# A change to a kernel

A Trainium2 kernel in Tile for eight cores. Each change is traced through the code before it is run; then its result is given, and at the end why.

## The kernel

This version passes the check below. Parts that the changes do not touch are left out, as marked.

~~~python
import numpy as np
import ml_dtypes
import concourse.bass as bass
import concourse.tile as tile
from concourse import mybir
F32 = mybir.dt.float32
BF = mybir.dt.bfloat16
FH = mybir.dt.float16
I32 = mybir.dt.int32
ALU = mybir.AluOpType
ACT = mybir.ActivationFunctionType
AX = mybir.AxisListType
P = 128
NTOK = 2048
CAUSAL = 2.0 ** 40
STEEP = 2.0 ** 60
WEDGE = 2.0 ** -12
L_MIN = 1.0e-28
L_MAX = 1.0e28
def input_shard_spec():
    return {
        "L0_attn_hidden_states": ("core_a", None, None),
        "L0_c": ("core_a", None),
    }
# ... lines 25 to 37 stand in the diff
    return np.repeat(tri * 1e-30, P, axis=0).astype(np.float32)
def kernel(tc, ins, outs):
    nc = tc.nc
    V, S, G, T, SY = nc.vector, nc.scalar, nc.gpsimd, nc.tensor, nc.sync
    out = outs[0]
    mk_dram = nc.inline_tensor(_const_masks(), name="cst_mk")
    sel_dram = nc.inline_tensor(_const_sel(), name="cst_sel")
    tri_dram = nc.inline_tensor(_const_tri(), name="cst_tri")
    with (
        tc.tile_pool(name="sb", bufs=1) as sb,
        tc.tile_pool(name="wk", bufs=2) as wk,
        tc.tile_pool(name="ps", bufs=1, space=bass.MemoryType.PSUM) as ps,
    ):
        def st(name, shape, dt=F32):
            return sb.tile(shape, dt, name=name)
        NB = {"S": 3, "D": 2, "c": 2, "m": 1}
        def pt(tag, shape=(P, 512), dt=F32):
            return ps.tile(list(shape), dt, tag=tag, name="ps_" + tag, bufs=NB[tag])
        x_sb = st("x_sb", [P, 4, 4, P], BF)
# ... lines 57 to 90 stand in the diff
        SY.dma_start(out=bofq[:, 0, :], in_=ins["L0_attn_bo"][:].partition_broadcast(P))
        SY.dma_start(out=bofq[:, 1, :], in_=ins["L0_attn_bfq"][:].partition_broadcast(P))
        rw = st("rw", [16, P], BF)
        SY.dma_start(out=rw[:], in_=ins["L0_ffn_router_w"][:, :])
        ebias = st("ebias", [P, 16], BF)
        SY.dma_start(out=ebias[:], in_=ins["L0_ffn_bias"][:].partition_broadcast(P))
        tri = st("tri", [P, 16])
        SY.dma_start(out=tri[:], in_=tri_dram[:])
        gw = st("gw", [P, 18, P], BF)
        uw = st("uw", [P, 18, P], BF)
        dw = st("dw", [P, 18, P], BF)
        SY.dma_start(out=gw[:, 16:18, :], in_=ins["L0_ffn_sh_gate_w"][:].rearrange("d (e f) -> d e f", e=2))
        SY.dma_start(out=uw[:, 16:18, :], in_=ins["L0_ffn_sh_up_w"][:].rearrange("d (e f) -> d e f", e=2))
        SY.dma_start(out=dw[:, 16:18, :], in_=ins["L0_ffn_sh_down_w"][:].rearrange("(e f) d -> f e d", e=2))
# ... lines 105 to 156 stand in the diff
            for r in range(4):
                T.transpose(tp[:, r], x_sb[:, s, r], ident)
# ... lines 159 to 185 stand in the diff
        mw = pt("m")
        T.matmul(mw[:, 0:2], lhsT=onesN[:], rhs=w32[:], start=True, stop=True)
        modA = pt("c")
        for i in range(2):
            T.matmul(modA[:, 0:384], lhsT=cs2[:, i:i + 1].broadcast_to([P, P]), rhs=wmod[:, 0:384], start=i == 0,
# ... lines 191 to 213 stand in the diff
        sm = st("sm", [P, 16])
# ... lines 215 to 363 stand in the diff
        BT = st("BT", [P, P + 1])
# ... lines 365 to 370 stand in the diff
            mod_g = modA[:, 2 * P:4 * P].rearrange("p (k d) -> p k d", k=2)
            S.activation(out=gab[:], in_=mod_g, func=ACT.Abs, scale=2.0)
# ... lines 373 to 453 stand in the diff
                if s <= 2 * h:
                    g += [(s, (0, 1), 0, 256), (s, (2, 3), 0, 256)]
                else:
                    g += [(s, (0, 1, 2, 3), P, P)]
            return g
        def scores(h, grp):
            s, rr, q0, w = grp
            n = len(rr)
            qs_ = slice(256 * h + q0, 256 * h + q0 + w)
            diag = s >= 2 * h
            dp = pt("D", (P, n, w))
            for k, r in enumerate(rr):
                T.matmul(dp[:, k], lhsT=fkT[:, s], rhs=fqz[:, r, qs_], start=k == 0,
                         stop=(k == n - 1 and not diag), skip_group_check=True)
            if diag:
                T.matmul(dp[:, :, 0:P], lhsT=ident, rhs=cmask[:, rr[0]:rr[-1] + 1], start=False, stop=True,
                         skip_group_check=True)
            sp = pt("S", (P, n, w))
            for k, r in enumerate(rr):
                T.matmul(sp[:, k], lhsT=xT[:, s, r], rhs=GT[:, qs_], start=k == 0, stop=False, skip_group_check=True)
            return dp, sp
        def wedge(h, grp):
            s, rr, q0, w = grp
            n = len(rr)
            qs_ = slice(256 * h + q0, 256 * h + q0 + w)
            m1 = wk.tile([P, n, w], BF, tag="m1", name="m1", bufs=3)
            m2 = wk.tile([P, n, w], BF, tag="m2", name="m2", bufs=3)
            for k, r in enumerate(rr):
                t = 4 * s + r
                E = G if k % 2 == 1 else V
                E.tensor_scalar(out=m1[:, k], in0=ab[:, 0, qs_], scalar1=F[:, t, 3:4], scalar2=STEEP,
                                op0=ALU.is_gt, op1=ALU.mult)
            for k, r in enumerate(rr):
                t = 4 * s + r
                V.scalar_tensor_tensor(out=m2[:, k], in0=ab[:, 1, qs_], scalar=F[:, t, 4:5], in1=m1[:, k],
                                       op0=ALU.is_lt, op1=ALU.mult)
            return m2
# ... lines 491 to 497 stand in the diff
            T.matmul(sp[:], lhsT=negI[:], rhs=rl_[:], start=False, stop=True, skip_group_check=True)
        def weights(grp, sp):
            s, rr, q0, w = grp
            ex = wk.tile([P, len(rr), w], BF, tag="ex", name="ex", bufs=3)
            for k, r in enumerate(rr):
                S.activation(out=ex[:, k], in_=sp[:, k], func=ACT.Exp, scale=ms[:, 4 * s + r, 1:2])
            return ex
        def values(grp, ex, ctx, first, last):
            s, rr, q0, w = grp
            for k, r in enumerate(rr):
# ... lines 508 to 510 left out
        def advance(gen, n=1):
            for _ in range(n):
                if gen is not None:
                    next(gen, None)
        x1 = st("x1", [P, 4, P])
        lsum = st("lsum", [P, 4])
        h2T = st("h2T", [P, 512], FH)
# ... lines 518 to 520 left out
        def post(h):
            sl = slice(2 * h, 2 * h + 2)
            cols = slice(256 * h, 256 * h + 256)
            def tt(name, shape, dt=F32):
                return wk.tile(shape, dt, name=name, tag=name, bufs=2)
            ap = pt("m", (P, 2, P + 1))
# ... lines 527 to 529 left out
            yield
            rl = tt("rl2", [P, 2])
            V.reciprocal(out=rl[:], in_=ap[:, :, P])
            for i in range(2):
                V.scalar_tensor_tensor(out=x1[:, 2 * h + i], in0=ap[:, i, 0:P], scalar=rl[:, i:i + 1],
                                       in1=xc[:, 2 * h + i], op0=ALU.mult, op1=ALU.add)
            G.tensor_copy(out=lsum[:, sl], in_=rl[:])
# ... lines 537 to 544 left out
            G.tensor_tensor(out=rs2[:], in0=rs2[:], in1=half4[:, 0:2], op=ALU.pow)
            xh2 = tt("xh2", [P, 2, P], FH)
            for i in range(2):
                V.tensor_scalar(out=xh2[:, i], in0=x1[:, 2 * h + i], scalar1=mv2[:, i, 0:1], scalar2=rs2[:, i:i + 1],
                                op0=ALU.subtract, op1=ALU.mult)
            yield
            yield
            yield
            tp2 = pt("m", (P, 2, P), FH)
            for i in range(2):
                T.transpose(tp2[:, i], xh2[:, i], ident_h[:])
            V.tensor_scalar(out=h2T[:, cols], in0=tp2[:].rearrange("p s i -> p (s i)"), scalar1=cb1_c[:],
                            scalar2=sb_c, op0=ALU.mult, op1=ALU.add)
            yield
            mr = pt("m", (P, 2, 16))
            for i in range(2):
                c0 = 256 * h + P * i
                T.matmul(mr[:, i], lhsT=h2T[:, c0:c0 + P], rhs=rwT[:], start=True, stop=True)
            sc = tt("sc", [P, 2, 16])
            S.activation(out=sc[:], in_=mr[:], func=ACT.Tanh, scale=0.5)
            yield
            V.tensor_scalar(out=sc[:], in0=sc[:], scalar1=0.5, scalar2=0.5, op0=ALU.mult, op1=ALU.add)
            ss = tt("ss", [P, 2, 16])
            V.tensor_tensor(out=ss[:], in0=sc[:], in1=ebias[:].unsqueeze(1).broadcast_to([P, 2, 16]), op=ALU.add)
# ... lines 569 to 581 left out
            yield
# ... lines 583 to 585 left out
            V.tensor_tensor(out=g4, in0=gv.unsqueeze(2).broadcast_to([P, 2, 4, 4]),
                            in1=gv.unsqueeze(3).broadcast_to([P, 2, 4, 4]), op=ALU.subtract)
            V.tensor_tensor(out=gt[:], in0=gt[:], in1=tri[:].unsqueeze(1).broadcast_to([P, 2, 16]), op=ALU.add)
            V.tensor_scalar(out=gt[:], in0=gt[:], scalar1=0.0, scalar2=None, op0=ALU.is_gt)
            rk = tt("rk", [P, 8])
            V.tensor_reduce(out=rk[:], in_=gt[:].rearrange("p s (a b) -> p (s a) b", a=4), axis=AX.X, op=ALU.add)
            gm = tt("gm", [P, 8])
            V.tensor_scalar(out=gm[:], in0=rk[:], scalar1=1.5, scalar2=None, op0=ALU.is_lt)
            yield
            mk = tt("mk", [P, 2, 16])
            V.scalar_tensor_tensor(out=mk[:].rearrange("p s (g k) -> p (s g) k", k=4),
                                   in0=ss[:].rearrange("p s (g k) -> p (s g) k", k=4), scalar=1.0,
                                   in1=gm[:].unsqueeze(2).broadcast_to([P, 8, 4]), op0=ALU.add, op1=ALU.mult)
# ... lines 599 to 607 left out
            yield
            tw = tt("tw", [P, 2])
            V.tensor_reduce(out=tw[:], in_=gsel[:], axis=AX.X, op=ALU.add)
            V.tensor_scalar(out=tw[:], in0=tw[:], scalar1=1e-20, scalar2=None, op0=ALU.add)
            V.reciprocal(out=tw[:], in_=tw[:])
            cmb = tt("cmb", [P, 2, 16], BF)
            V.scalar_tensor_tensor(out=cmb[:], in0=gsel[:], scalar=2.5, in1=tw[:].unsqueeze(2).broadcast_to([P, 2, 16]),
                                   op0=ALU.mult, op1=ALU.mult)
            yield
            tpc = pt("m", (16, 2, P), BF)
            for i in range(2):
                T.transpose(tpc[:, i], cmb[:, i], ident)
            V.tensor_copy(out=cmT[:, cols], in_=tpc[:].rearrange("e s i -> e (s i)"))
            SY.dma_start(out=scr[h], in_=cmT[:, cols])
            for q in range(2):
                SY.dma_start(out=cbc[:, h, 8 * q:8 * q + 8, :].rearrange("p e t -> p (e t)"),
# ... lines 624 to 628 left out
        def up_half(n):
            h, k = units[n]
            tsl = slice(256 * h, 256 * h + 256)
            hp = pt("S", (P, 2, 256))
            up = pt("D", (P, 2, 256))
            for j in range(2):
                T.matmul(hp[:, j], lhsT=gw[:, 2 * k + j], rhs=h2T[:, tsl], start=True, stop=True)
            for j in range(2):
                T.matmul(up[:, j], lhsT=uw[:, 2 * k + j], rhs=h2T[:, tsl], start=True, stop=True)
            sl_ = wk.tile([P, 2, 256], BF, tag="sl", name="sl", bufs=3)
            S.activation(out=sl_[:], in_=hp[:], func=ACT.Silu)
# ... lines 640 to 651 stand in the diff
            h, k = units[n]
            if k == 8:
                yps[h] = pt("c", (P, 2, P))
            yp = yps[h]
            g = hid.pop(n)
            for j in range(2):
                for i in range(2):
                    T.matmul(yp[:, i], lhsT=g[:, j, P * i:P * i + P], rhs=dw[:, 2 * k + j],
                             start=(k == 8 and j == 0 and i == 0), stop=(k == 7 and j == 1),
                             skip_group_check=True)
            if k == 7:
                yg = wk.tile([P, 2, P], F32, tag="yg", name="yg", bufs=2)
                V.tensor_tensor(out=yg[:], in0=yp[:], in1=gb_r.unsqueeze(1).broadcast_to([P, 2, P]), op=ALU.mult)
                V.tensor_tensor(out=mine[:, 2 * h:2 * h + 2], in0=yg[:], in1=x1[:, 2 * h:2 * h + 2], op=ALU.add)
        every = [st("every%d" % q, [P, 8, P], BF) for q in range(4)]
        ov = out.rearrange("a (s p c) d -> p a s c d", s=4, p=P)
        def exchange(h):
            ev = [every[2 * h], every[2 * h + 1]]
            with tc.collective(replica_groups=[list(range(8))], shared_outs=[e[:] for e in ev], sems=1) as col:
                (recv,) = col.sems
                inc = 0
                for i in range(2):
                    inc += col.remote_dma_broadcast_einops(ev[i][:], mine[:, 2 * h + i], remote_sem=recv,
                                                           repeat="R p d -> S p R d")
# ... lines 676 to 683 stand in the diff
        ctx, dps, sps, m2s, exs = {}, {}, {}, {}, {}
        posts = None
        side = None
        def attention_step(i):
            nonlocal posts
            if 0 <= i - 3 < NG:
                h, g = seq[i - 3]
                first = i - 3 in (0, nA)
                last = i - 3 in (nA - 1, NG - 1)
                if first:
                    ctx[h] = pt("c", (P, 256))
                values(g, exs.pop(i - 3), ctx[h], first, last)
            if i < NG:
                h, g = seq[i]
                dps[i], sps[i] = scores(h, g)
                m2s[i] = wedge(h, g)
            if 0 <= i - 1 < NG:
                rl_ = distance(seq[i - 1][1], dps.pop(i - 1))
                penal(sps[i - 1], rl_, m2s.pop(i - 1))
            if 0 <= i - 2 < NG:
                exs[i - 2] = weights(seq[i - 2][1], sps.pop(i - 2))
# ... lines 705 to 736 stand in the diff
~~~

## The check

Each version is built for the chip and then run in the instruction-level simulator with its race detector on. The run must end, and the outputs must be finite and agree with the reference within bounds. A version can fail by a data race, a semaphore race, a deadlock, NaN or inf, wrong values, a read of memory that it has not written, or a refusal by the build. The simulator fills memory that was never written with NaN and refuses most reads of bytes that still belong to an earlier tile. Tile gives a tile its slot at its first write; tiles of one tag take their slots in the order in which the code first writes them, while other ready work may be reordered; a deadlock over slots is found when the kernel is built.

## Change 1, to the kernel above

~~~diff
--- before.py
+++ after.py
@@ -25,13 +25,13 @@
 def _const_masks():
     p = np.arange(P)
     diff = p[:, None] - p[None, :]
-    incl = np.where(diff > 0, CAUSAL, 0.0)
-    strict = np.where(diff >= 0, CAUSAL, 0.0)
+    incl = np.where(diff > 0, -0.5 * CAUSAL, 0.0)
+    strict = np.where(diff >= 0, -0.5 * CAUSAL, 0.0)
     return np.concatenate([incl] * 4 + [strict] * 3, axis=1).astype(ml_dtypes.bfloat16)
 def _const_sel():
     sel = np.zeros((P, 2, P), np.float32)
     for i in range(2):
-        sel[[10 + i, 12 + i, 14 + i], i, :] = 1.0
+        sel[[3 + i, 8 + i, 10 + i], i, :] = 1.0
     return sel.reshape(P, 2 * P).astype(ml_dtypes.bfloat16)
 def _const_tri():
     tri = (np.arange(4)[:, None] > np.arange(4)[None, :]).astype(np.float32).reshape(1, 16)
@@ -57,34 +57,30 @@
         xv = ins["L0_attn_hidden_states"][:].rearrange("b (s p r) d -> (b p) s r d", s=4, p=P)
         c_col = st("c_col", [P, 1], BF)
         wmod = st("wmod", [P, 6 * P], BF)
+        tq = st("tq", [P, 2], BF)
+        SY.dma_start(out=x_sb[:, 0], in_=xv[:, 0])
         SY.dma_start(out=c_col[:], in_=ins["L0_c"][:].rearrange("a d -> d a"))
-        SY.dma_start(out=x_sb[:, 0:2], in_=xv[:, 0:2])
+        SY.dma_start(out=x_sb[:, 1], in_=xv[:, 1])
         SY.dma_start(out=wmod[:], in_=ins["L0_wmod"][:, :])
         SY.dma_start(out=x_sb[:, 2:4], in_=xv[:, 2:4])
+        SY.dma_start(out=tq[:], in_=ins["L0_attn_Wtq"][:].rearrange("q d -> d q"))
         Wq = st("Wq", [P, P], BF)
         Wk = st("Wk", [P, P], BF)
         Wv = st("Wv", [P, P], BF)
         Wo = st("Wo", [P, P], BF)
-        tq = st("tq", [P, 2], BF)
         bcol = st("bcol", [P, 2], BF)
-        ident_t = st("ident_t", [P, P], BF)
-        ident = ident_t[:]
-        G.memset(ident_t[:], 0.0)
-        G.affine_select(out=ident_t[:], in_=ident_t[:], pattern=[[-1, P]], base=0, channel_multiplier=1,
-                        compare_op=ALU.not_equal, fill=1.0)
-        G.dma_start(out=tq[:], in_=ins["L0_attn_Wtq"][:].rearrange("q d -> d q"))
-        G.dma_start(out=Wk[:], in_=ins["L0_attn_Wk"][:, :])
-        G.dma_start(out=Wq[:], in_=ins["L0_attn_Wq"][:, :])
-        G.dma_start(out=bcol[:, 0:1], in_=ins["L0_attn_bq"][:].unsqueeze(1))
+        SY.dma_start(out=Wq[:], in_=ins["L0_attn_Wq"][:, :])
+        SY.dma_start(out=Wk[:], in_=ins["L0_attn_Wk"][:, :])
+        sel = st("sel", [P, 2, P], BF)
+        SY.dma_start(out=sel[:].rearrange("p k q -> p (k q)"), in_=sel_dram[:])
+        SY.dma_start(out=bcol[:, 0:1], in_=ins["L0_attn_bq"][:].unsqueeze(1))
         mtab = st("mtab", [P, 7, P], BF)
         SY.dma_start(out=mtab[:].rearrange("p k q -> p (k q)"), in_=mk_dram[:])
-        sel = st("sel", [P, 2, P], BF)
-        SY.dma_start(out=sel[:].rearrange("p k q -> p (k q)"), in_=sel_dram[:])
-        SY.dma_start(out=Wv[:], in_=ins["L0_attn_Wv"][:, :])
-        SY.dma_start(out=Wo[:], in_=ins["L0_attn_Wo"][:, :])
-        SY.dma_start(out=bcol[:, 1:2], in_=ins["L0_attn_bv"][:].unsqueeze(1))
         btq = st("btq", [P, 2], BF)
         SY.dma_start(out=btq[:], in_=ins["L0_attn_btq"][:].partition_broadcast(P))
+        SY.dma_start(out=Wo[:], in_=ins["L0_attn_Wo"][:, :])
+        SY.dma_start(out=Wv[:], in_=ins["L0_attn_Wv"][:, :])
+        SY.dma_start(out=bcol[:, 1:2], in_=ins["L0_attn_bv"][:].unsqueeze(1))
         wf_rows = st("wf_rows", [2, P], BF)
         SY.dma_start(out=wf_rows[:], in_=ins["L0_attn_Wfq"][:].rearrange("d q -> q d"))
         bofq = st("bofq", [P, 2, P], BF)
@@ -105,52 +101,70 @@
         SY.dma_start(out=gw[:, 0:16, :], in_=ins["L0_ffn_gate_w"][:].rearrange("e d f -> d e f"))
         SY.dma_start(out=uw[:, 0:16, :], in_=ins["L0_ffn_up_w"][:].rearrange("e d f -> d e f"))
         SY.dma_start(out=dw[:, 0:16, :], in_=ins["L0_ffn_down_w"][:].rearrange("e f d -> f e d"))
-        onesN = st("onesN", [P, P])
-        G.memset(onesN[:], 1.0 / NTOK)
-        fq = st("fq", [P, 4, 32], BF)
-        G.memset(fq[:], 0.0)
-        G.memset(fq[:, :, 2:3], 1.0)
-        G.memset(fq[:, :, 7:8], 1.0)
-        fk = st("fk", [P, 16, 32], BF)
-        G.memset(fk[:], 0.0)
-        G.memset(fk[:, :, 8:10], 1.0)
-        half4 = st("half4", [P, 4])
-        G.memset(half4[:], -0.5)
-        ones1 = st("ones1", [1, P])
-        G.memset(ones1[:], 1.0)
-        xf = x_sb[:].rearrange("p s r d -> p (s r) d")
-        z0 = st("z0", [P, 16, P], FH)
-        z = st("z", [P, 16, P], FH)
-        for s in range(2):
-            ts_ = slice(4 * s, 4 * s + 4)
-            G.tensor_tensor(out=z0[:, ts_], in0=xf[:, ts_],
-                            in1=xf[:, ts_, P - 1:P].broadcast_to([P, 4, P]), op=ALU.subtract)
-        fqz = st("fqz", [P, 4, 512], BF)
-        G.memset(fqz[:], 0.0)
-        order = {mybir.EngineType.PE, mybir.EngineType.Activation, mybir.EngineType.DVE}
-        prologue = tc.manual_schedule(engines=order)
-        prologue.__enter__()
+        order = {mybir.EngineType.PE, mybir.EngineType.Activation, mybir.EngineType.DVE, mybir.EngineType.Pool}
+        manual = tc.manual_schedule(engines=order)
+        manual.__enter__()
         cc = V.partition_id() % 4
         epsb = st("epsb", [P, 4])
         V.memset(epsb[:], 1e-5)
         eps1 = st("eps1", [P, 1])
         V.tensor_copy(out=eps1[:], in_=epsb[:, bass.ds(cc, 1)])
+        ident_t = st("ident_t", [P, P], BF)
+        ident = ident_t[:]
+        G.memset(ident_t[:], 0.0)
+        G.affine_select(out=ident_t[:], in_=ident_t[:], pattern=[[-1, P]], base=0, channel_multiplier=1,
+                        compare_op=ALU.not_equal, fill=1.0)
+        onesN = st("onesN", [P, P])
+        G.memset(onesN[:], 1.0 / NTOK)
+        ident_h = st("ident_h", [P, P], FH)
+        G.tensor_copy(out=ident_h[:], in_=ident)
+        fq = st("fq", [P, 4, 32], BF)
+        G.memset(fq[:], 0.0)
+        G.memset(fq[:, :, 14:16], 1.0)
+        fk = st("fk", [P, 16, 32], BF)
+        G.memset(fk[:], 0.0)
+        G.memset(fk[:, :, 2:3], 1.0)
+        G.memset(fk[:, :, 7:8], 1.0)
+        half4 = st("half4", [P, 4])
+        G.memset(half4[:], -0.5)
+        xf = x_sb[:].rearrange("p s r d -> p (s r) d")
+        z0 = st("z0", [P, 16, P], FH)
+        z = st("z", [P, 16, P], FH)
+        def z0_slab(s):
+            ts_ = slice(4 * s, 4 * s + 4)
+            G.tensor_tensor(out=z0[:, ts_], in0=xf[:, ts_],
+                            in1=xf[:, ts_, P - 1:P].broadcast_to([P, 4, P]), op=ALU.subtract)
+        def z_slab(s):
+            ts_ = slice(4 * s, 4 * s + 4)
+            G.tensor_tensor(out=z[:, ts_], in0=z0[:, ts_], in1=ms[:, ts_, 1:2].broadcast_to([P, 4, P]), op=ALU.mult)
+            G.memset(z[:, ts_, P - 1:P], 1.0)
+        z0_slab(0)
+        negI = st("negI", [P, P], BF)
+        G.tensor_scalar(out=negI[:], in0=ident, scalar1=-1.0, scalar2=None, op0=ALU.mult)
+        fqz = st("fqz", [P, 4, 512], BF)
+        G.memset(fqz[:], 0.0)
         ce = st("ce", [P, 1])
         S.activation(out=ce[:], in_=c_col[:], func=ACT.Exp, scale=-1.0)
         warm = st("warm", [P, 1])
         S.activation(out=warm[:], in_=ce[:], func=ACT.Sqrt)
-        ce1 = st("ce1", [P, 1])
-        V.tensor_scalar(out=ce1[:], in0=ce[:], scalar1=1.0, scalar2=None, op0=ALU.add)
-        V.reciprocal(out=ce1[:], in_=ce1[:])
-        cs = st("cs", [P, 1])
-        V.tensor_tensor(out=cs[:], in0=ce1[:], in1=c_col[:], op=ALU.mult)
-        cs2 = st("cs2", [P, 2], BF)
-        V.tensor_copy(out=cs2[:, 0:1], in_=cs[:])
-        V.tensor_tensor(out=cs2[:, 1:2], in0=cs[:], in1=cs2[:, 0:1], op=ALU.subtract)
         bst = st("bst", [P, 16, 6])
         def stats(t0, t1):
             for t in range(t0, t1):
                 V.bn_stats(out=bst[:, t], in_=xf[:, t])
+        stats(0, 1)
+        ce1 = st("ce1", [P, 1])
+        V.tensor_scalar(out=ce1[:], in0=ce[:], scalar1=1.0, scalar2=None, op0=ALU.add)
+        stats(1, 2)
+        V.reciprocal(out=ce1[:], in_=ce1[:])
+        stats(2, 3)
+        cs = st("cs", [P, 1])
+        V.tensor_tensor(out=cs[:], in0=ce1[:], in1=c_col[:], op=ALU.mult)
+        stats(3, 4)
+        cs2 = st("cs2", [P, 2], BF)
+        V.tensor_copy(out=cs2[:, 0:1], in_=cs[:])
+        stats(4, 5)
+        V.tensor_tensor(out=cs2[:, 1:2], in0=cs[:], in1=cs2[:, 0:1], op=ALU.subtract)
+        stats(5, 8)
         xT = st("xT", [P, 4, 4, P], BF)
         def transp(s):
             tp = pt("S" if s < 3 else "D", (P, 4, P), BF)
@@ -159,27 +173,21 @@
             return tp
         tps = [transp(0), transp(1)]
         modC = pt("m")
-        for n, k in enumerate((0, 1, 3, 4)):
+        for n, k in enumerate((1, 0, 3, 4)):
             for i in range(2):
                 T.matmul(modC[:, n:n + 1], lhsT=wmod[:, k * P:(k + 1) * P], rhs=cs2[:, i:i + 1],
                          start=i == 0, stop=i == 1)
-        ident_h = st("ident_h", [P, P], FH)
-        S.copy(out=ident_h[:], in_=ident)
-        negI = st("negI", [P, P], BF)
-        S.activation(out=negI[:], in_=ident, func=ACT.Copy, scale=-1.0)
-        stats(0, 5)
         S.copy(out=xT[:, 0], in_=tps[0][:])
         S.copy(out=xT[:, 1], in_=tps[1][:])
         mcol = st("mcol", [P, 4])
         V.tensor_copy(out=mcol[:], in_=modC[:, 0:4])
-        sa_c = mcol[:, 0:1]
+        sa_c = mcol[:, 1:2]
         sb_c = mcol[:, 2:3]
-        stats(5, 6)
+        stats(8, 9)
         ca1_c = st("ca1_c", [P, 1])
-        V.tensor_scalar(out=ca1_c[:], in0=mcol[:, 1:2], scalar1=1.0, scalar2=None, op0=ALU.add)
+        V.tensor_scalar(out=ca1_c[:], in0=mcol[:, 0:1], scalar1=1.0, scalar2=None, op0=ALU.add)
         cb1_c = st("cb1_c", [P, 1])
         V.tensor_scalar(out=cb1_c[:], in0=mcol[:, 3:4], scalar1=1.0, scalar2=None, op0=ALU.add)
-        stats(6, 7)
         w32 = st("w32", [P, 2])
         V.tensor_scalar(out=w32[:], in0=tq[:], scalar1=ca1_c[:], scalar2=None, op0=ALU.mult)
         tps += [transp(2), transp(3)]
@@ -191,23 +199,30 @@
                      stop=False, skip_group_check=True)
             T.matmul(modA[:, 384:512], lhsT=cs2[:, i:i + 1].broadcast_to([P, P]), rhs=wmod[:, 640:768], start=False,
                      stop=i == 1, skip_group_check=True)
+        z0_slab(1)
+        Wq32 = st("Wq32", [P, P])
+        G.tensor_copy(out=Wq32[:], in_=Wq[:])
+        z0_slab(2)
+        z0_slab(3)
         ca1_r = st("ca1_r", [P, P])
         S.copy(out=xT[:, 2], in_=tps[2][:])
         S.copy(out=xT[:, 3], in_=tps[3][:])
         S.activation(out=ca1_r[:], in_=modA[:, P:2 * P], func=ACT.Identity, bias=1.0)
-        stats(7, 10)
+        stats(9, 11)
         whl = st("whl", [P, 2, 2], FH)
         V.scalar_tensor_tensor(out=w32[:], in0=mw[:, 0:2], scalar=-float(NTOK) / P, in1=w32[:], op0=ALU.mult,
                                op1=ALU.add)
-        stats(10, 11)
+        stats(11, 12)
         V.tensor_copy(out=whl[:, 0], in_=w32[:])
-        stats(11, 12)
+        stats(12, 13)
         V.tensor_tensor(out=whl[:, 1], in0=w32[:], in1=whl[:, 0], op=ALU.subtract)
-        stats(12, 16)
-        mq = pt("D", (P, 16, 2))
+        stats(13, 15)
+        x_own = st("x_own", [P, 4, P], BF)
+        V.tensor_copy(out=x_own[:].unsqueeze(2), in_=x_sb[:, :, bass.ds(cc, 1), :])
+        stats(15, 16)
+        mq = pt("D", (P, 16, 2, 2))
         for t in range(16):
-            for i in range(2):
-                T.matmul(mq[:, t], lhsT=xT[:, t // 4, t % 4], rhs=whl[:, i], start=i == 0, stop=i == 1)
+            T.matmul(mq[:, t], lhsT=xT[:, t // 4, t % 4], rhs=whl[:], start=True, stop=True)
         ms = st("ms", [P, 16, 2])
         dm = st("dm", [P, 16])
         vs = st("vs", [P, 16])
@@ -215,149 +230,134 @@
         V.tensor_tensor(out=dm[:], in0=bst[:, :, 1], in1=bst[:, :, 4], op=ALU.subtract)
         V.tensor_tensor(out=vs[:], in0=bst[:, :, 2], in1=bst[:, :, 5], op=ALU.add)
         V.scalar_tensor_tensor(out=dm[:], in0=dm[:], scalar=32.0, in1=dm[:], op0=ALU.mult, op1=ALU.mult)
-        V.tensor_tensor(out=sm[:], in0=bst[:, :, 1], in1=bst[:, :, 4], op=ALU.add)
+        G.tensor_tensor(out=sm[:], in0=bst[:, :, 1], in1=bst[:, :, 4], op=ALU.add)
         V.tensor_tensor(out=vs[:], in0=vs[:], in1=dm[:], op=ALU.add)
-        V.tensor_scalar(out=ms[:, :, 0], in0=sm[:], scalar1=0.5, scalar2=None, op0=ALU.mult)
+        G.tensor_scalar(out=ms[:, :, 0], in0=sm[:], scalar1=0.5, scalar2=None, op0=ALU.mult)
         sd = st("sd", [P, 16])
         S.activation(out=sd[:], in_=vs[:], func=ACT.Sqrt, scale=1.0 / P, bias=eps1[:])
         wks = st("wks", [P, P])
         wsum = st("wsum", [P, 1])
+        mqs = st("mqs", [P, 16, 2])
+        V.tensor_reduce(out=mqs[:], in_=mq[:].rearrange("p t i k -> p t k i"), axis=AX.X, op=ALU.add)
         V.scalar_tensor_tensor(out=wks[:], in0=ca1_r[:], scalar=float(P) ** -0.5, in1=Wk[:], op0=ALU.mult,
                                op1=ALU.mult, accum_out=wsum[:])
-        Wq32 = st("Wq32", [P, P])
-        S.copy(out=Wq32[:], in_=Wq[:])
         V.reciprocal(out=ms[:, :, 1], in_=sd[:])
+        qa = st("qa", [P, 16, 2])
+        V.tensor_tensor(out=qa[:], in0=mqs[:], in1=ms[:, :, 1:2].broadcast_to([P, 16, 2]), op=ALU.mult)
         V.tensor_scalar(out=wsum[:], in0=wsum[:], scalar1=1.0 / P, scalar2=None, op0=ALU.mult)
-        qa = st("qa", [P, 16, 2])
-        V.tensor_tensor(out=qa[:], in0=mq[:], in1=ms[:, :, 1:2].broadcast_to([P, 16, 2]), op=ALU.mult)
-        V.tensor_scalar(out=wks[:], in0=wks[:], scalar1=wsum[:], scalar2=None, op0=ALU.subtract)
         mm = pt("D", (P, 16, 2))
         T.matmul(mm[:], lhsT=onesN[:], rhs=qa[:], start=True, stop=True)
+        V.tensor_scalar(out=wks[:], in0=wks[:], scalar1=wsum[:], scalar2=None, op0=ALU.subtract)
         mA = pt("m")
         T.matmul(mA[:, 0:P], lhsT=Wq32[:], rhs=wks[:], start=True, stop=True)
-        x_own = st("x_own", [P, 4, P], BF)
-        V.tensor_copy(out=x_own[:].unsqueeze(2), in_=x_sb[:, :, bass.ds(cc, 1), :])
+        mean = st("mean", [P, 2])
+        V.tensor_reduce(out=mean[:], in_=mm[:].rearrange("p t k -> p k t"), axis=AX.X, op=ALU.add)
         mso = st("mso", [P, 4, 2])
         V.tensor_copy(out=mso[:].unsqueeze(2),
                       in_=ms[:].rearrange("p (s r) k -> p s r k", s=4)[:, :, bass.ds(cc, 1), :])
-        mean = st("mean", [P, 2])
-        V.tensor_reduce(out=mean[:], in_=mm[:].rearrange("p t k -> p k t"), axis=AX.X, op=ALU.add)
-        xo = st("xo", [P, 4, P], FH)
-        def own_norm(s):
-            V.tensor_scalar(out=xo[:, s], in0=x_own[:, s], scalar1=mso[:, s, 0:1], scalar2=mso[:, s, 1:2],
-                            op0=ALU.subtract, op1=ALU.mult)
-        own_norm(0)
+        nmr = st("nmr", [P, 4])
+        G.tensor_tensor(out=nmr[:], in0=mso[:, :, 0], in1=mso[:, :, 1], op=ALU.mult)
+        G.tensor_scalar(out=nmr[:], in0=nmr[:], scalar1=-1.0, scalar2=None, op0=ALU.mult)
         F = st("F", [P, 16, 5])
+        m4 = st("m4", [P, 16, 4])
         V.tensor_tensor(out=F[:, :, 0:2], in0=qa[:], in1=mean[:].unsqueeze(1).broadcast_to([P, 16, 2]),
                         op=ALU.subtract)
+        V.scalar_tensor_tensor(out=m4[:, :, 0:2], in0=F[:, :, 0:2], scalar=-0.5, in1=F[:, :, 0:2], op0=ALU.mult,
+                               op1=ALU.mult)
+        V.scalar_tensor_tensor(out=F[:, :, 3], in0=F[:, :, 0], scalar=-WEDGE, in1=F[:, :, 1], op0=ALU.mult,
+                               op1=ALU.add)
+        V.tensor_tensor(out=F[:, :, 2], in0=m4[:, :, 0], in1=m4[:, :, 1], op=ALU.add)
+        V.scalar_tensor_tensor(out=F[:, :, 4], in0=F[:, :, 0], scalar=WEDGE, in1=F[:, :, 1], op0=ALU.mult,
+                               op1=ALU.add)
+        Fo = st("Fo", [P, 4, 5])
+        V.tensor_copy(out=Fo[:].unsqueeze(2),
+                      in_=F[:].rearrange("p (s r) k -> p s r k", s=4)[:, :, bass.ds(cc, 1), :])
+        G.tensor_copy(out=fk[:, :, 0:2], in_=F[:, :, 0:2])
+        G.tensor_copy(out=fk[:, :, 14:15], in_=F[:, :, 2:3])
+        G.tensor_tensor(out=fk[:, :, 12:14], in0=F[:, :, 0:2], in1=fk[:, :, 0:2], op=ALU.subtract)
+        G.tensor_copy(out=fk[:, :, 5:7], in_=F[:, :, 0:2])
+        G.tensor_tensor(out=fk[:, :, 15:16], in0=F[:, :, 2:3], in1=fk[:, :, 14:15], op=ALU.subtract)
+        fmid = st("fmid", [P, 4, 5])
+        V.tensor_copy(out=fq[:, :, 0:5], in_=Fo[:])
+        V.tensor_tensor(out=m4[:, :, 2], in0=F[:, :, 0], in1=F[:, :, 1], op=ALU.mult)
+        V.tensor_tensor(out=fmid[:], in0=Fo[:], in1=fq[:, :, 0:5], op=ALU.subtract)
+        V.tensor_copy(out=fq[:, :, 12:14], in_=Fo[:, :, 0:2])
+        V.tensor_copy(out=fq[:, :, 5:10], in_=fmid[:])
+        V.tensor_tensor(out=m4[:, :, 3], in0=F[:, :, 2], in1=F[:, :, 2], op=ALU.mult)
+        V.tensor_tensor(out=fq[:, :, 10:12], in0=fmid[:, :, 3:5], in1=fq[:, :, 8:10], op=ALU.subtract)
+        fq4 = st("fq4", [P, 4, 4, 32], BF)
+        V.tensor_copy(out=fq4[:], in_=fq[:].unsqueeze(2).broadcast_to([P, 4, 4, 32]))
+        xo = st("xo", [P, 4, P], FH)
+        for s in range(4):
+            S.activation(out=xo[:, s], in_=x_own[:, s], func=ACT.Identity, scale=mso[:, s, 1:2], bias=nmr[:, s:s + 1])
         AT = st("AT", [P, P], FH)
         S.activation(out=AT[:], in_=mA[:, 0:P], func=ACT.Copy, scale=ca1_c[:])
         AT1 = st("AT1", [P, P])
         S.copy(out=AT1[:], in_=mA[:, 0:P])
-        own_norm(1)
-        m4 = st("m4", [P, 16, 4])
-        V.tensor_tensor(out=m4[:, :, 0:2], in0=F[:, :, 0:2], in1=F[:, :, 0:2], op=ALU.mult)
-        V.scalar_tensor_tensor(out=F[:, :, 3], in0=F[:, :, 0], scalar=-WEDGE, in1=F[:, :, 1], op0=ALU.mult,
-                               op1=ALU.add)
-        V.scalar_tensor_tensor(out=F[:, :, 4], in0=F[:, :, 0], scalar=WEDGE, in1=F[:, :, 1], op0=ALU.mult,
-                               op1=ALU.add)
-        V.tensor_tensor(out=F[:, :, 2], in0=m4[:, :, 0], in1=m4[:, :, 1], op=ALU.add)
-        V.tensor_tensor(out=m4[:, :, 2], in0=F[:, :, 0], in1=F[:, :, 1], op=ALU.mult)
-        V.tensor_copy(out=fk[:, :, 0:3], in_=F[:, :, 0:3])
-        V.tensor_tensor(out=m4[:, :, 3], in0=F[:, :, 2], in1=F[:, :, 2], op=ALU.mult)
-        Fo = st("Fo", [P, 4, 5])
-        V.tensor_copy(out=Fo[:].unsqueeze(2),
-                      in_=F[:].rearrange("p (s r) k -> p s r k", s=4)[:, :, bass.ds(cc, 1), :])
-        V.tensor_tensor(out=fk[:, :, 5:8], in0=F[:, :, 0:3], in1=fk[:, :, 0:3], op=ALU.subtract)
-        V.tensor_copy(out=fk[:, :, 3:5], in_=F[:, :, 0:2])
-        V.tensor_copy(out=fq[:, :, 10:12], in_=Fo[:, :, 3:5])
-        V.tensor_scalar(out=fq[:, :, 0:2], in0=Fo[:, :, 0:2], scalar1=-2.0, scalar2=None, op0=ALU.mult)
-        V.tensor_copy(out=fq[:, :, 8:9], in_=Fo[:, :, 2:3])
-        abr = st("abr", [P, 4, 2])
-        V.tensor_tensor(out=abr[:], in0=Fo[:, :, 3:5], in1=fq[:, :, 10:12], op=ALU.subtract)
-        V.scalar_tensor_tensor(out=fq[:, :, 3:5], in0=Fo[:, :, 0:2], scalar=-2.0, in1=fq[:, :, 0:2], op0=ALU.mult,
-                               op1=ALU.subtract)
-        V.tensor_scalar(out=fq[:, :, 5:7], in0=Fo[:, :, 0:2], scalar1=-2.0, scalar2=None, op0=ALU.mult)
-        V.tensor_copy(out=fq[:, :, 12:14], in_=abr[:])
-        V.tensor_tensor(out=fq[:, :, 9:10], in0=Fo[:, :, 2:3], in1=fq[:, :, 8:9], op=ALU.subtract)
-        V.tensor_tensor(out=fq[:, :, 14:16], in0=abr[:], in1=fq[:, :, 12:14], op=ALU.subtract)
-        fq4 = st("fq4", [P, 4, 4, 32], BF)
-        V.tensor_copy(out=fq4[:], in_=fq[:].unsqueeze(2).broadcast_to([P, 4, 4, 32]))
-        m4p = pt("m", (P, 16, 4))
-        T.matmul(m4p[:], lhsT=onesN[:], rhs=m4[:], start=True, stop=True)
+        tq32 = st("tq32", [P, 2])
+        G.tensor_copy(out=tq32[:], in_=tq[:])
+        bq32 = st("bq32", [P, 1])
+        G.tensor_copy(out=bq32[:], in_=bcol[:, 0:1])
+        z_slab(0)
         tpk = pt("D", (P, 4, P), BF)
-        for s in range(4):
-            T.transpose(tpk[:, s], fk[:, 4 * s:4 * s + 4, :].rearrange("p r k -> p (r k)"), ident)
         tpq = pt("D", (P, 512), BF)
         for s in range(4):
             T.transpose(tpq[:, P * s:P * s + P], fq4[:, s].rearrange("p g k -> p (g k)"), ident)
-        own_norm(2)
-        own_norm(3)
         tpx = pt("S", (P, 4, P), FH)
         for s in range(4):
             T.transpose(tpx[:, s], xo[:, s], ident_h[:])
-        e4 = st("e4", [P, 4])
-        V.tensor_reduce(out=e4[:], in_=m4p[:].rearrange("p t k -> p k t"), axis=AX.X, op=ALU.add)
-        ab = st("ab", [P, 2, 512])
-        def spread(r):
+        for s in range(4):
+            T.transpose(tpk[:, s], fk[:, 4 * s:4 * s + 4, :].rearrange("p r k -> p (r k)"), ident)
+        def spread(E, r):
             rg = slice(32 * r, 32 * r + 32)
-            S.copy(out=fqz[rg, r], in_=tpq[rg])
+            (E.copy if E is S else E.tensor_copy)(out=fqz[rg, r], in_=tpq[rg])
         def broadcast(i):
             bp_ = pt("S")
             T.matmul(bp_[:], lhsT=sel[:, i], rhs=fqz[:, 0], start=True, stop=True)
             return bp_
-        spread(0)
+        spread(V, 0)
         bps = [broadcast(0), broadcast(1)]
-        spread(1)
+        xoT = st("xoT", [P, 4, P], FH)
+        S.copy(out=xoT[:], in_=tpx[:])
+        spread(V, 1)
+        ab = st("ab", [P, 2, 512])
+        fkT = st("fkT", [P, 4, P], BF)
         S.copy(out=ab[:, 0], in_=bps[0][:])
-        fkT = st("fkT", [P, 4, P], BF)
         V.tensor_copy(out=fkT[:], in_=tpk[:])
+        m4p = pt("m", (P, 16, 4))
+        T.matmul(m4p[:], lhsT=onesN[:], rhs=m4[:], start=True, stop=True)
+        e4 = st("e4", [P, 4])
+        V.tensor_reduce(out=e4[:], in_=m4p[:].rearrange("p t k -> p k t"), axis=AX.X, op=ALU.add)
+        mG = pt("S")
+        T.matmul(mG[:], lhsT=AT[:], rhs=xoT[:].rearrange("p s i -> p (s i)"), start=True, stop=True)
         e1 = st("e1", [P, 1])
         V.tensor_tensor(out=e1[:], in0=e4[:, 0:1], in1=e4[:, 1:2], op=ALU.add)
-        q4 = st("q4", [P, 3])
-        q1 = st("q1", [P, 2])
-        V.scalar_tensor_tensor(out=q4[:], in0=e4[:, 0:3], scalar=4.0, in1=e4[:, 0:3], op0=ALU.mult, op1=ALU.mult,
-                               accum_out=q1[:, 0:1])
-        xoT = st("xoT", [P, 4, P], FH)
-        V.tensor_copy(out=xoT[:], in_=tpx[:])
-        V.scalar_tensor_tensor(out=q1[:, 1:2], in0=e1[:], scalar=-2.0, in1=e1[:], op0=ALU.mult, op1=ALU.mult)
+        ed = st("ed", [P, 2])
+        V.tensor_tensor(out=ed[:, 0:1], in0=e4[:, 0:1], in1=e4[:, 1:2], op=ALU.subtract)
         vv = st("vv", [P, 1])
-        V.scalar_tensor_tensor(out=vv[:], in0=e4[:, 3:4], scalar=2.0, in1=q1[:, 0:1], op0=ALU.mult, op1=ALU.add)
-        V.tensor_tensor(out=q4[:, 2:3], in0=q4[:, 2:3], in1=q1[:, 1:2], op=ALU.add)
+        V.tensor_tensor(out=vv[:], in0=e4[:, 2:3], in1=e4[:, 2:3], op=ALU.mult)
+        V.scalar_tensor_tensor(out=ed[:, 1:2], in0=ed[:, 0:1], scalar=ed[:, 0:1], in1=e4[:, 3:4], op0=ALU.mult,
+                               op1=ALU.add)
+        V.tensor_copy(out=ab[:, 1], in_=bps[1][:])
+        n2 = float(NTOK) ** 2
+        V.tensor_tensor(out=vv[:], in0=vv[:], in1=ed[:, 1:2], op=ALU.add)
+        V.tensor_scalar(out=vv[:], in0=vv[:], scalar1=8.0 * n2 / (n2 - 1.0), scalar2=1e-30, op0=ALU.mult, op1=ALU.max)
         e2s = st("e2s", [P, 1])
-        V.tensor_scalar(out=e2s[:], in0=e1[:], scalar1=-2.0 * STEEP, scalar2=None, op0=ALU.mult)
-        V.tensor_tensor(out=vv[:], in0=vv[:], in1=q4[:, 2:3], op=ALU.add)
-        bq32 = st("bq32", [P, 1])
-        V.tensor_copy(out=bq32[:], in_=bcol[:, 0:1])
-        n2 = float(NTOK) ** 2
-        V.tensor_scalar(out=vv[:], in0=vv[:], scalar1=n2 / (n2 - 1.0), scalar2=1e-30, op0=ALU.mult, op1=ALU.max)
-        V.tensor_copy(out=ab[:, 1], in_=bps[1][:])
+        V.tensor_scalar(out=e2s[:], in0=e1[:], scalar1=4.0 * STEEP, scalar2=None, op0=ALU.mult)
         sdt = st("sdt", [P, 1])
         S.activation(out=sdt[:], in_=vv[:], func=ACT.Sqrt)
         mg = pt("m")
         T.matmul(mg[:, 0:1], lhsT=AT1[:], rhs=sa_c, start=True, stop=False)
         T.matmul(mg[:, 0:1], lhsT=wks[:], rhs=bq32[:], start=False, stop=True)
-        mG = pt("S")
-        T.matmul(mG[:], lhsT=AT[:], rhs=xoT[:].rearrange("p s i -> p (s i)"), start=True, stop=True)
-        g0 = st("g0", [P, 1])
-        V.tensor_copy(out=g0[:], in_=mg[:, 0:1])
+        T.matmul(mg[:, 1:3], lhsT=sa_c.broadcast_to([P, P]), rhs=tq32[:], start=True, stop=True)
+        g0 = st("g0", [P, 3])
+        V.tensor_copy(out=g0[:], in_=mg[:, 0:3])
         nthr = st("nthr", [P, 1])
         V.scalar_tensor_tensor(out=nthr[:], in0=sdt[:], scalar=-1.25 * STEEP, in1=e2s[:], op0=ALU.mult, op1=ALU.add)
         GT = st("GT", [P, 512], FH)
-        S.activation(out=GT[:], in_=mG[:], func=ACT.Identity, bias=g0[:])
-        spread(2)
-        spread(3)
+        S.activation(out=GT[:], in_=mG[:], func=ACT.Identity, bias=g0[:, 0:1])
         cmask = st("cmask", [P, 4, P], BF)
         V.tensor_copy(out=cmask[:], in_=mtab[:, bass.ds(3 - cc, 4), :])
-        prologue.__exit__(None, None, None)
-        for s in range(2, 4):
-            ts_ = slice(4 * s, 4 * s + 4)
-            G.tensor_tensor(out=z0[:, ts_], in0=xf[:, ts_],
-                            in1=xf[:, ts_, P - 1:P].broadcast_to([P, 4, P]), op=ALU.subtract)
-        for s in range(4):
-            ts_ = slice(4 * s, 4 * s + 4)
-            G.tensor_tensor(out=z[:, ts_], in0=z0[:, ts_], in1=ms[:, ts_, 1:2].broadcast_to([P, 4, P]), op=ALU.mult)
-            G.memset(z[:, ts_, P - 1:P], 1.0)
         gab2 = st("gab2", [P, 2, P])
         ga_r = gab2[:, 0]
         gb_r = gab2[:, 1]
@@ -365,6 +365,14 @@
         xc = st("xc", [P, 4, P])
         rwT = st("rwT", [P, 16], BF)
         def output_side():
+            spread(S, 2)
+            spread(S, 3)
+            z_slab(1)
+            yield
+            tpo = pt("m", (P, P), BF)
+            T.transpose(tpo[:], Wo[:], ident)
+            WoT = st("WoT", [P, P], BF)
+            S.copy(out=WoT[:], in_=tpo[:])
             sa_r = st("sa_r", [P, P])
             S.copy(out=sa_r[:], in_=modA[:, 0:P])
             gab = st("gab", [P, 2, P])
@@ -373,81 +381,71 @@
             gsg = st("gsg", [P, 2, P])
             V.tensor_scalar(out=gsg[:], in0=mod_g, scalar1=0.0, scalar2=-0.5, op0=ALU.is_ge, op1=ALU.add)
             V.scalar_tensor_tensor(out=gab2[:], in0=gab[:], scalar=0.5, in1=gsg[:], op0=ALU.max, op1=ALU.mult)
-            yield
-            tpo = pt("m", (P, P), BF)
-            T.transpose(tpo[:], Wo[:], ident)
-            WoT = st("WoT", [P, P], BF)
-            S.copy(out=WoT[:], in_=tpo[:])
-            yield
-            mB = pt("m")
-            T.matmul(mB[:, 0:P], lhsT=Wv[:], rhs=WoT[:], start=True, stop=True)
-            BT0 = st("BT0", [P, P])
-            V.tensor_tensor(out=BT0[:], in0=mB[:, 0:P], in1=ga_r, op=ALU.mult)
-            BT1 = st("BT1", [P, P])
-            V.tensor_scalar(out=BT1[:], in0=BT0[:], scalar1=ca1_c[:], scalar2=None, op0=ALU.mult)
-            yield
             dropM = st("dropM", [P, P])
             G.tensor_scalar(out=dropM[:], in0=ident, scalar1=-1.0 / P, scalar2=None, op0=ALU.add)
             G.memset(dropM[:, P - 1:P], 0.0)
+            cq = st("cq", [P, 2])
+            G.tensor_tensor(out=cq[:], in0=g0[:, 1:3], in1=btq[:], op=ALU.add)
+            G.tensor_tensor(out=cq[:], in0=cq[:], in1=mean[:], op=ALU.add)
+            qo = st("qo", [P, 4, 2])
+            G.tensor_tensor(out=qo[:], in0=Fo[:, :, 0:2], in1=cq[:].unsqueeze(1).broadcast_to([P, 4, 2]), op=ALU.add)
+            qs = st("qs", [P, 4, 2])
+            G.tensor_tensor(out=qs[:], in0=qo[:], in1=qo[:], op=ALU.mult)
+            qn = st("qn", [P, 4])
+            G.tensor_tensor(out=qn[:], in0=qs[:, :, 0], in1=qs[:, :, 1], op=ALU.add)
+            G.tensor_scalar(out=qn[:], in0=qn[:], scalar1=1e-24, scalar2=None, op0=ALU.max)
+            G.tensor_tensor(out=qn[:], in0=qn[:], in1=half4[:], op=ALU.pow)
+            qr = st("qr", [P, 4, 2], BF)
+            G.tensor_tensor(out=qr[:], in0=qo[:], in1=qn[:].unsqueeze(2).broadcast_to([P, 4, 2]), op=ALU.mult)
+            z_slab(2)
+            yield
+            mB = pt("m")
+            T.matmul(mB[:, 0:P], lhsT=Wv[:], rhs=WoT[:], start=True, stop=True)
+            mBs = st("mBs", [P, P])
+            S.copy(out=mBs[:], in_=mB[:, 0:P])
+            dg0 = st("dg0", [P, P])
+            G.tensor_tensor(out=dg0[:], in0=ca1_r[:], in1=ga_r, op=ALU.mult)
+            dg = st("dg", [P, P], FH)
+            G.tensor_tensor(out=dg[:], in0=dg0[:], in1=ident, op=ALU.mult)
+            t1 = st("t1", [P, P])
+            G.tensor_tensor(out=t1[:], in0=sa_r[:], in1=bofq[:, 0], op=ALU.add)
+            t2 = st("t2", [P, P])
+            G.tensor_scalar(out=t2[:], in0=bofq[:, 1], scalar1=0.1, scalar2=None, op0=ALU.mult)
+            G.tensor_tensor(out=t1[:], in0=t1[:], in1=t2[:], op=ALU.add)
+            yield
+            BT1 = st("BT1", [P, P])
+            V.scalar_tensor_tensor(out=BT1[:], in0=mBs[:], scalar=ca1_c[:], in1=ga_r, op0=ALU.mult, op1=ALU.mult)
+            cps = pt("m")
+            T.matmul(cps[:, 0:P], lhsT=bcol[:, 1:2].broadcast_to([P, P]), rhs=WoT[:], start=True, stop=False)
+            T.matmul(cps[:, 0:P], lhsT=sa_c.broadcast_to([P, P]), rhs=mBs[:], start=False, stop=True)
+            crow = st("crow", [P, P])
+            V.tensor_tensor(out=crow[:], in0=cps[:, 0:P], in1=t1[:], op=ALU.add)
+            z_slab(3)
+            yield
             mB2 = pt("m")
             T.matmul(mB2[:, 0:P], lhsT=dropM[:], rhs=BT1[:], start=True, stop=True)
             S.copy(out=BT[:, 0:P], in_=mB2[:, 0:P])
             V.tensor_copy(out=BT[:, P:P + 1], in_=ident_t[:, P - 1:P])
-            yield
-            mc1 = pt("m")
-            T.matmul(mc1[0:1, 0:P], lhsT=bcol[:, 1:2], rhs=WoT[:], start=True, stop=True)
-            crow = st("crow", [1, P])
-            V.tensor_tensor(out=crow[:], in0=mc1[0:1, 0:P], in1=bofq[0:1, 0, :], op=ALU.add)
-            V.scalar_tensor_tensor(out=crow[:], in0=bofq[0:1, 1, :], scalar=0.1, in1=crow[:], op0=ALU.mult, op1=ALU.add)
-            V.tensor_tensor(out=crow[:], in0=crow[:], in1=sa_r[0:1], op=ALU.add)
-            V.tensor_tensor(out=crow[:], in0=crow[:], in1=gab2[0:1, 0], op=ALU.mult)
-            yield
-            mc2 = pt("m")
-            T.matmul(mc2[0:1, 0:P], lhsT=sa_c, rhs=BT0[:], start=True, stop=True)
-            V.tensor_tensor(out=crow[:], in0=crow[:], in1=mc2[0:1, 0:P], op=ALU.add)
-            dg = st("dg", [P, P], FH)
-            dg0 = st("dg0", [P, P])
-            G.tensor_tensor(out=dg0[:], in0=ca1_r[:], in1=ga_r, op=ALU.mult)
-            G.tensor_tensor(out=dg[:], in0=dg0[:], in1=ident, op=ALU.mult)
-            tq32 = st("tq32", [P, 2])
-            G.tensor_copy(out=tq32[:], in_=tq[:])
-            sa_b = st("sa_b", [P, P])
-            G.tensor_copy(out=sa_b[:], in_=sa_c.broadcast_to([P, P]))
-            yield
-            mw2 = pt("m")
-            T.matmul(mw2[:, 0:2], lhsT=sa_b[:], rhs=tq32[:], start=True, stop=True)
-            cq = st("cq", [P, 2])
-            V.tensor_tensor(out=cq[:], in0=mw2[:, 0:2], in1=btq[:], op=ALU.add)
-            V.tensor_tensor(out=cq[:], in0=cq[:], in1=mean[:], op=ALU.add)
-            qo = st("qo", [P, 4, 2])
-            V.tensor_tensor(out=qo[:], in0=Fo[:, :, 0:2], in1=cq[:].unsqueeze(1).broadcast_to([P, 4, 2]), op=ALU.add)
-            qs = st("qs", [P, 4, 2])
-            V.tensor_tensor(out=qs[:], in0=qo[:], in1=qo[:], op=ALU.mult)
-            qn = st("qn", [P, 4])
-            V.tensor_tensor(out=qn[:], in0=qs[:, :, 0], in1=qs[:, :, 1], op=ALU.add)
-            V.tensor_scalar(out=qn[:], in0=qn[:], scalar1=1e-24, scalar2=None, op0=ALU.max)
-            G.tensor_tensor(out=qn[:], in0=qn[:], in1=half4[:], op=ALU.pow)
-            qr = st("qr", [P, 4, 2], BF)
-            V.tensor_tensor(out=qr[:], in0=qo[:], in1=qn[:].unsqueeze(2).broadcast_to([P, 4, 2]), op=ALU.mult)
+            V.tensor_tensor(out=crow[:], in0=crow[:], in1=ga_r, op=ALU.mult)
+            wfr = st("wfr", [2, P], BF)
+            V.scalar_tensor_tensor(out=wfr[:], in0=wf_rows[:], scalar=0.1, in1=gab2[0:2, 0], op0=ALU.mult, op1=ALU.mult)
             yield
             tpn = pt("m", (2, 4, P), BF)
             for s in range(4):
                 T.transpose(tpn[:, s], qr[:, s], ident)
             qrT = st("qrT", [2, 4, P], BF)
-            V.tensor_copy(out=qrT[:], in_=tpn[:])
-            wfr = st("wfr", [2, P], BF)
-            V.scalar_tensor_tensor(out=wfr[:], in0=wf_rows[:], scalar=0.1, in1=gab2[0:2, 0], op0=ALU.mult, op1=ALU.mult)
+            S.copy(out=qrT[:], in_=tpn[:])
+            xw = st("xw", [P, 4, P])
+            G.tensor_tensor(out=xw[:], in0=x_own[:], in1=crow[:].unsqueeze(1).broadcast_to([P, 4, P]), op=ALU.add)
             yield
             bp = pt("m", (P, 4, P))
             for s in range(4):
                 T.matmul(bp[:, s], lhsT=xoT[:, s], rhs=dg[:], start=True, stop=False)
-                T.matmul(bp[:, s], lhsT=qrT[:, s], rhs=wfr[:], start=False, stop=False)
-                T.matmul(bp[:, s], lhsT=ones1[:], rhs=crow[:], start=False, stop=True)
-            V.tensor_tensor(out=xc[:], in0=x_own[:], in1=bp[:], op=ALU.add)
-            yield
+                T.matmul(bp[:, s], lhsT=qrT[:, s], rhs=wfr[:], start=False, stop=True)
+            V.tensor_tensor(out=xc[:], in0=xw[:], in1=bp[:], op=ALU.add)
             tpr = pt("m", (P, 16), BF)
             T.transpose(tpr[:, 0:16], rw[:], ident[0:16, 0:16])
-            V.tensor_copy(out=rwT[:], in_=tpr[:, 0:16])
+            S.copy(out=rwT[:], in_=tpr[:, 0:16])
         def groups(h):
             g = []
             for s in range(2 * h + 2):
@@ -491,7 +489,7 @@
         def distance(grp, dp):
             s, rr, q0, w = grp
             rl_ = wk.tile([P, len(rr), w], BF, tag="rl", name="rl", bufs=3)
-            S.activation(out=rl_[:], in_=dp[:], func=ACT.Relu, scale=STEEP, bias=nthr[:])
+            S.activation(out=rl_[:], in_=dp[:], func=ACT.Relu, scale=-2.0 * STEEP, bias=nthr[:])
             return rl_
         def penal(sp, rl_, m2):
             T.matmul(sp[:], lhsT=negI[:], rhs=m2[:], start=False, stop=False, skip_group_check=True)
@@ -640,12 +638,13 @@
             g1 = wk.tile([P, 2, 256], BF, tag="g1", name="g1", bufs=12)
             V.tensor_tensor(out=g1[:], in0=up[:], in1=sl_[:], op=ALU.mult)
             hid[n] = g1
+        pool_units = ((0, 1, 3, 4, 6), (0, 3))
         def combine(n):
             h, k = units[n]
             if k == 8:
                 return
             g2 = wk.tile([P, 2, 256], BF, tag="g2", name="g2", bufs=6)
-            E = G if k % 2 == 0 else V
+            E = G if k in pool_units[h] else V
             E.tensor_tensor(out=g2[:], in0=hid[n][:], in1=cbc[:, h, 2 * k:2 * k + 2, :], op=ALU.mult)
             hid[n] = g2
         def down(n):
@@ -676,8 +675,7 @@
                 col.wait_inc(recv, inc, acquire=[e[:] for e in ev])
             for i in range(2):
                 for a in range(2):
-                    (SY, S)[i].dma_start(out=ov[:, a, 2 * h + i], in_=ev[i][:, 4 * a:4 * a + 4])
-        order2 = {mybir.EngineType.PE, mybir.EngineType.Activation}
+                    SY.dma_start(out=ov[:, a, 2 * h + i], in_=ev[i][:, 4 * a:4 * a + 4])
         seq = [(0, g) for g in groups(0)] + [(1, g) for g in groups(1)]
         nA = len(groups(0))
         NG = len(seq)
@@ -705,32 +703,30 @@
             if i - 3 in (nA - 1, NG - 1):
                 h = seq[i - 3][0]
                 S.copy(out=ctxs[:, h], in_=ctx[h][:])
-        with tc.manual_schedule(engines=order2):
-            side = output_side()
-            for i in range(NG + 3):
-                attention_step(i)
-                advance(side, 2 if i < 8 else 1)
-                if i == nA + 2:
-                    posts = post(0)
-                advance(posts)
-            for _ in range(20):
-                advance(posts)
-            postb = post(1)
-            lag = 5
-            for n in range(18 + lag):
-                if n < 18:
-                    up_half(n)
-                advance(postb)
-                if 0 <= n - 2 < 9:
-                    combine(n - 2)
-                if 0 <= n - lag < 9:
-                    down(n - lag)
-                if n - lag == 8:
-                    exchange(0)
-            for _ in range(20):
-                advance(postb)
-            for n in range(9, 18):
-                combine(n)
-            for n in range(9, 18):
-                down(n)
+        side = output_side()
+        for i in range(NG + 3):
+            advance(side, 2 if i == 1 else 1)
+            attention_step(i)
+            if i == NG + 1:
+                S.activation(out=warm[:], in_=warm[:], func=ACT.Silu)
+            if i == nA + 2:
+                posts = post(0)
+            advance(posts)
+        postb = post(1)
+        lag = 10
+        for n in range(18 + lag):
+            if n < 18:
+                up_half(n)
+            advance(posts)
+            advance(postb)
+            if 0 <= n - 8 < 9:
+                combine(n - 8)
+            if 0 <= n - lag < 9:
+                down(n - lag)
+            if n - lag == 8:
+                exchange(0)
+            if n > 17 and n - 9 < 18:
+                combine(n - 9)
+                down(n - 9)
+        manual.__exit__(None, None, None)
         exchange(1)
~~~

### Trace

Step 1, the hunks in order.
- Masks take -0.5*CAUSAL, and `sel` rows become 3+i, 8+i, 10+i.
- Input DMAs all move to SY. Constants and `z0`/`z` move into one manual schedule that now includes Pool.
- `stats` calls are interleaved. modC columns become (1,0,3,4). `ident_h` and `negI` go to G.
- `mq` becomes (P,16,2,2), reduced to `mqs`.
- The features `F`, `fq`, `fk`, `m4`, the threshold chain and `g0` [P,3] are rewritten. `xo` goes to S.
- `output_side` is reordered into seven chunks. `distance` scales by -2*STEEP.
- `pool_units`, lag 10 and the interleaved `posts`/`postb` are new. Output DMAs go on SY only.

Step 2, modC and means. Is `sa_c` still block 0? n=0 holds k=1 and n=1 holds k=0. `ca1_c` reads `mcol[:, 0:1]` and `sa_c` reads `mcol[:, 1:2]`, so both match. In mq, one matmul per t gives high and low products in four columns. The reduce over "p t k i" adds them. Each start=True clears bits, not data, as the Trainium skill's PSUM page says, and nothing there accumulates, so earlier columns survive.

Step 3, feature product. `m4[:, :, 0:2]` is -0.5 f², so F2 = n = -0.5|f|². Contents of fq:
- 0,1 f high; 2 n high; 3,4 a,b high.
- 5,6 f mid; 7 n mid; 8,9 a,b mid.
- 10,11 a,b low; 12,13 f high; 14,15 ones.

Contents of fk: 0,1 f high; 2 one; 5,6 f high; 7 one; 12,13 f mid; 14 n high; 15 n mid; 3,4 and 8 to 11 zero. The sum is fq·fk to the cross terms plus n_q plus n_k, which is -half the squared distance. `scale=-2.0 * STEEP` restores it, and -0.5*CAUSAL times -2 gives +CAUSAL. The `sel` rows 3,8,10 and 4,9,11 pick a and b in three parts. Rows beyond 31 of `fqz[:, 0]` are the memset zeros.

Step 4, threshold. Let a,b be the old means of f², so e4 holds -a/2, -b/2, E[f0f1], and a quarter of E|f|⁴. The old vv is 2E4 + 4(a²+b²) + 8c² - 2(a+b)² = 2E4 + 2(a-b)² + 8c². The new one is 8(c² + (a-b)²/4 + E4/4), which is equal. `e2s` is 4*STEEP*(-(a+b)/2), the old value. The `n2` factor stays.

Step 5, new operands. `xo` = x*rstd + `nmr`, with nmr = -mean*rstd from G after V writes `mso`. Does any G instruction touch PSUM? `cq` reads `g0`, `dg0` reads `ca1_r` and `gab2`, `xw` reads `x_own` and `crow`: all SBUF. `mg[:, 1:3]` starts a group in the bank of a finished group, so clearing its bits costs nothing. The fp32 `sa_c.broadcast_to([P, P])` is a step-0 stationary operand, one partition step in dim 0; the Trainium skill gives no rule against it, and operand alignment is kept. This remains a small risk.

Step 6, output row. Old crow was (bv·WoT + bo + 0.1bfq + sa)*ga + sa·(mB*ga). New is (bv·WoT + sa·mBs + t1)*ga. They are the same. `crow` is now on all partitions through the broadcast lhsT, so adding it in `xw` replaces the `ones1` matmul. Names removed (`ones1`, `BT0`, `sa_b`, `own_norm`) have no printed use left.

Step 7, PSUM slots in forced order. Tag m: modC, mw, mA, m4p, mg. mA is read by S (`AT`, `AT1`) ahead of anything that needs m4p. m4p is read by V before `g0`. Then come tpo, mB, cps, mB2, tpn, bp, tpr, each read within its own chunk. Tag D: transp(3), mq, mm, then tpq and tpk by first write. These need mq and mm freed by `mqs` and `mean`, both earlier on V. dp of group 0 follows spread(S,2) and spread(S,3) in chunk 0. Tag S: tpx, bps0, bps1, mG are freed by `xoT`, `ab[:, 0]`, `ab[:, 1]` and `GT`. No reader stands behind a writer that awaits it.

Step 8, side timing. There are 3 groups for h=0 and 7 for h=1, so nA=3 and NG=10. i=0 runs chunk 0; i=1 chunks 1,2; i=2 chunk 3; i=5 chunk 6. Slab 1 of z is written at i=0 and first read at i=5. Slab 3 is written at i=2. `post(0)` starts at i=5, after `xc`, `BT` and `rwT` are emitted.

Step 9, can interleaved posts deadlock on the single m slot? `ap` of post(1) is written at n=0 and read by V after its yield, at n=1. posts has had 8 advances (i=5..12). Printed chunks put `tpc` in the 11th, so it comes at n=2 or later. At n=1 posts runs chunk 10, which has no m tile. Any hidden yields push tpc later still, where only self-contained m uses of postb stand. Had tpc fallen at n=1, V would have read it before ap and jammed; the three bare yields plus the rest keep it away. h2T for h=0 is chunk 5, at i=9, before up_half(0).

Step 10, cbc and hid. combine(1) at n=9 follows 18 advances of posts; combine(10) at n=19 follows 20 of postb. Lines 537-544, 569-581, 583-585 and 599-607 are left out, so further yields are unseen, but the margin is seven or more. g1 live count peaks at 10 (n=9: units 0..9, with unit 0 held until down(0) at n=10), under 12. At n=16 it is units 8..16, nine. g2 is combined at n and downed at n+2, about three live of 6. In the tail, n=18..26 does combine and down for units 9..17, and n=27 adds nothing. exchange(0) at n=18 follows down(8), which writes `mine[:, 0:2]`.

Step 11, tags c and space. modA is last read at i=1; ctx[0] comes at i=3 and ctx[1] at i=6; yps[0] at n=10 and yps[1] at n=18 find freed slots. The growth is `xw` at 2 KiB plus a few 512-byte rows. wk tiles of post have bufs=2 for two instances.

Step 12, weighing. No fault was met. The algebra of the sign flip closes in all its consumers. The riskiest new access is tpc of post(0) beside ap of post(1) in the one m slot, closed by the yields after `xh2` that place it at n=2 or later. What remains is the fp32 broadcast stationary operand and the Pool order around the collective, whose sends still precede its waits in the code. The forecast is a pass.

Verdict before the run: it passes the check (chance of passing: 84 in 100).

### Result

The version passed the check.

## Why change 1 passed

A near version deadlocked:

~~~text
concourse.bass_interp.DeadlockException: Deadlock detected!
Tile ps_m_638 (needed by I-639, InstMatmult from kernel.py::443) is waiting for a slot of tag 'm' of pool 'ps' (bufs=1); all of that tag's slots are held by ps_m_635.
If the tiles on a line above must be live at the same time, raise bufs= for their tag or give some of them another tag.
Core 0, ins I-640, InstMatmult from kernel.py::444 deadlocked waiting for instruction I-639, InstMatmult from kernel.py::443 to start in instruction I-640
Core 0, ins I-641, InstMatmult from kernel.py::443 deadlocked waiting for instruction I-640, InstMatmult from kernel.py::444 to start in instruction I-641
[cut]
~~~

From that version to this one:

~~~diff
--- before.py
+++ after.py
@@ -350,7 +350,7 @@
         T.matmul(mg[:, 0:1], lhsT=AT1[:], rhs=sa_c, start=True, stop=False)
         T.matmul(mg[:, 0:1], lhsT=wks[:], rhs=bq32[:], start=False, stop=True)
-        T.matmul(mg[:, 2:4], lhsT=sa_c.broadcast_to([P, P]), rhs=tq32[:], start=True, stop=True)
-        g0 = st("g0", [P, 4])
-        V.tensor_copy(out=g0[:], in_=mg[:, 0:4])
+        T.matmul(mg[:, 1:3], lhsT=sa_c.broadcast_to([P, P]), rhs=tq32[:], start=True, stop=True)
+        g0 = st("g0", [P, 3])
+        V.tensor_copy(out=g0[:], in_=mg[:, 0:3])
         nthr = st("nthr", [P, 1])
         V.scalar_tensor_tensor(out=nthr[:], in0=sdt[:], scalar=-1.25 * STEEP, in1=e2s[:], op0=ALU.mult, op1=ALU.add)
@@ -386,5 +386,5 @@
             G.memset(dropM[:, P - 1:P], 0.0)
             cq = st("cq", [P, 2])
-            G.tensor_tensor(out=cq[:], in0=g0[:, 2:4], in1=btq[:], op=ALU.add)
+            G.tensor_tensor(out=cq[:], in0=g0[:, 1:3], in1=btq[:], op=ALU.add)
             G.tensor_tensor(out=cq[:], in0=cq[:], in1=mean[:], op=ALU.add)
             qo = st("qo", [P, 4, 2])
@@ -706,5 +706,5 @@
         side = output_side()
         for i in range(NG + 3):
-            advance(side)
+            advance(side, 2 if i == 1 else 1)
             attention_step(i)
             if i == NG + 1:
~~~

The near version broke at the seam between `output_side()` and `post(0)`, which share `NB["m"] = 1`. Tag m tiles in `output_side()` are read inside their own chunk, but `ap` of `post` is written before a `yield` and read by V only on the next advance.

`output_side()` has six yields, so seven chunks, 0 to 6. With `advance(side, 2 if i == 1 else 1)` placed before `attention_step(i)`, chunk 6 (`bp`, `xc`, `tpr`) is issued at i=5. `post(0)` is created later in that same trip, since nA + 2 = 5. So `bp` is written and read before `ap` is first written.

The near version had plain `advance(side)`, so chunk 6 fell at i=6, after `ap` took the only slot at i=5. V's fixed order then put `xc`, which reads `bp`, before `V.reciprocal(out=rl[:], in_=ap[:, :, P])`. `bp` waited for the slot of `ap`, whose readers stood behind `xc`. The message shows this: `ps_m_638`, needed by matmul I-639, waits while `ps_m_635` holds all slots of `'m'`. Counted from the hunk headers, lines 443 and 444 are the two matmuls of the loop over `bp`, so 638 is `bp`. The code first writes `ap` as the last tile of tag m before `bp`, so 635 is `ap`. The other lines that differ move columns of `mg` and `g0`. They touch no slot: both versions give `mg` the same tag and the same reader. The near version's copy of `mg[:, 0:4]` also took in column 1, which no matmul writes; that is a separate fault, and the message shown does not concern it. The rule comes from the message (bufs=1) and the code's manual order.

On a chip. No chip run of this version is shown, and a pass in the simulator leaves that open.

The trace in hindsight. The forecast was right. Step 8 decided it, with "i=5 chunk 6" and `post(0)` starting at i=5 after `xc`; recounted, both hold. It used them for data order only. Step 7 noted that the side tiles are read within their chunks, but did not set `bp` against `ap` of `post(0)`. Step 12 ranked a different pair highest, `tpc` of `post(0)` against `ap` of `post(1)`. That count also holds: 8 advances by i=12, so the 11th comes at n=2. Steps 9 and 10 leave hidden yields open, and the z read in step 8 rests on the left-out body of `values`. The pass settles, for the checker only, the fp32 broadcast operand and the Pool order around the collective.

To carry over. When generators that share a one-slot PSUM tag are interleaved under a manual schedule, find each tile held across a `yield` and count trips to check that no other generator first writes that tag, with its reader ahead on the same engine, before the held tile is read.
